# A change to a kernel

A Trainium2 kernel in raw Bass. Each change is traced through the code before it is run; then its result is given, and at the end why.

## The inputs

The reference program's inputs, by name, type and shape:

~~~text
x: float32 [2, 512, 128]
ctx_1024: float32 [2, 154, 128]
mask_BxS2_bk0: bool [2, 154]
mask_BxS_ik0: int32 [2, 512]
L0_xattn_Wq: float32 [32, 128]
L0_xattn_bq: float32 [32]
L0_xattn_Wk: float32 [32, 128]
L0_xattn_bk: float32 [32]
L0_xattn_Wo: float32 [128, 1024]
L0_xattn_bo: float32 [128]
L0_ffn_ln1_w: float32 [128]
L0_ffn_ln1_b: float32 [128]
L0_ffn_ln2_w: float32 [128]
L0_ffn_ln2_b: float32 [128]
L0_ffn_conv_w: float32 [128, 1, 3]
L0_ffn_attn_w: float32 [128, 384]
L0_ffn_proj_w: float32 [128, 128]
L0_ffn_router_w: float32 [128, 4]
L0_ffn_expert_wv: float32 [4, 128, 1024]
L0_ffn_expert_proj: float32 [4, 512, 128]
L1_xattn_Wq: float32 [128, 1024]
L1_xattn_Wkv: float32 [128, 2048]
L1_xattn_Wout: float32 [1024, 128]
L1_xattn_bout: float32 [128]
L1_ffn_Win: float32 [128, 64]
L1_ffn_bin_: float32 [64]
L1_ffn_W1: float32 [64, 16]
L1_ffn_b1: float32 [64, 16]
L1_ffn_W2: float32 [64, 16]
L1_ffn_b2: float32 [64]
L1_ffn_Wout: float32 [64, 128]
L1_ffn_bout: float32 [128]
~~~

## The kernel

This version passes the check below. Parts that the changes do not touch are left out, as marked.

~~~python
from contextlib import ExitStack
import numpy as np
import concourse.bass as bass
from concourse import mybir
F32 = mybir.dt.float32
BF16 = mybir.dt.bfloat16
I32 = mybir.dt.int32
U8 = mybir.dt.uint8
ALU = mybir.AluOpType
ACT = mybir.ActivationFunctionType
AX = mybir.AxisListType
P = 128
B, T, D = 2, 512, 128
QT = T // P
NT = B * QT
KEYS = 154
# ... lines 17 to 19 left out
HB, HDB = 16, 8
# ... lines 21 to 23 left out
UW = GH * KEYS
# ... lines 25 to 31 left out
LEAST = -3.0e38
# ... lines 33 to 36 left out
SPLIT = 9 * HDB
SHIFT = SPLIT + 3
HG = 4
(V_LN1W, V_LN1B, V_LN2W, V_LN2B, V_CONV, V_W1, V_B1, V_W2, V_BIN, V_B2, V_BQ, V_BK, V_HM) = (
    0, 1, 2, 3, 4, 7, 15, 23, 31, 32, 33, 34, 35)
V_N = 43
R_BO, R_BOUT1, R_BOUT2, R_RANK, R_N = 0, 1, 2, 3, 4
class Own:
    def __init__(self, eng, sem):
        self.eng, self.sem, self.n = eng, sem, 0
    def __call__(self, ins):
        ins.then_inc(self.sem, 1)
        self.n += 1
    def wait(self):
        self.eng.wait_ge(self.sem, self.n)
class Carve:
    def __init__(self, tensor):
        self.t, self.at = tensor, 0
    def f32(self, cols, rows=P):
        a = self.t[0:rows, self.at:self.at + cols]
        self.at += cols
        return a
    def bf16(self, cols, rows=P):
        return self.f32(cols // 2, rows).bitcast(BF16)
def program(nc, t_in, out):
    ctx = ExitStack()
    with ctx:
        def sb(name, shape, dt=F32):
            return ctx.enter_context(nc.sbuf_tensor(name, shape, dt))
        def sem(name):
            return ctx.enter_context(nc.semaphore(name))
        X = sb("X", [P, NT, D])
        U = sb("U", [P, NT, D])
        XN = sb("XN", [P, NT, D])
        XT = sb("XT", [P, B, T])
        HT = sb("HT", [P, B, T + 2])
        HC2 = sb("HC2", [P, B, T])
        vec = sb("vec", [P, V_N])
        rowv = sb("rowv", [P, R_N, D])
        cst = sb("cst", [P, 3, P])
        cstb = sb("cstb", [P, 3, P], BF16)
        cossin = sb("cossin", [P, 2, T])
        ctxT = sb("ctxT", [P, B, KPAD])
        ones = sb("ones", [P, P])
        onesb = sb("onesb", [P, P], BF16)
        maskx = sb("maskx", [P, NT], I32)
        rowbias = sb("rowbias", [P, NT])
        stats = sb("stats", [P, NT, 6])
        mv = sb("mv", [P, NT, 2])
        ve = sb("ve", [P, NT])
        rstd = sb("rstd", [P, NT])
        minus_half = sb("minus_half", [P, NT])
        mraw = sb("mraw", [P, 2, GH])
        umax = sb("umax", [P, 2, GH])
        usum = sb("usum", [P, 3, GH])
        urec = sb("urec", [P, 3, GH])
# ... lines 93 to 98 stand in the diff
        mx = sb("mx", [P, 2, NT])
        chosen = sb("chosen", [P, B, QT + 1, E], BF16)
        beforeb = sb("beforeb", [P, P], BF16)
        fullk = sb("fullk", [P, E, QT])
        slotk = sb("slotk", [P, SLOTS, E - 1])
        lower = sb("lower", [P, 2 * E, E * QT])
        over = sb("over", [P, E, QT])
        sums = sb("sums", [P, 2 * E, E * QT])
        place = sb("place", [P, 2 * E])
        rank = sb("rank", [P, 2, QT, E])
        posf = sb("posf", [P, QT])
        pos = sb("pos", [P, B, QT], I32)
        past = sb("past", [P, SLOTS, E - 1])
        slotw = sb("slotw", [P, SLOTS, E - 1])
        slot_ef = sb("slot_ef", [P, 1])
        slot_e = sb("slot_e", [P, B, 1], I32)
        zrow = sb("zrow", [P, D])
        rw = sb("rw", [P, E])
        rw2 = sb("rw2", [P, E])
        rwc = sb("rwc", [P, E])
        lbias = sb("lbias", [P, E])
        ln2b = sb("ln2b", [P, P])
        b2r = sb("b2r", [M1, P])
        wout2 = sb("wout2", [P, D])
        WW = sb("WW", [P, GH, D])
        win2 = sb("win2", [P, P])
        cbias = sb("cbias", [P, D])
        aqkv = sb("aqkv", [P, 5, P])
        projw = sb("projw", [P, D])
        kkC = sb("kkC", [P, B, HC * KEYS])
        vwCm = sb("vwCm", [P, B, HC * D])
        vwCr = sb("vwCr", [P, B, HC // 4, D])
        cw = sb("cw", [P, 7632])
        c = Carve(cw)
        wkC = c.f32(HC * HDC)
        wvC = c.f32(HC * HDC)
        wqT = c.f32(HC * HDC).rearrange("p (c d) -> p c d", c=8)
        woutZ = c.f32(HC * D).rearrange("p (c j o) -> p c j o", c=8, j=2)
        kz = c.f32(2 * 2 * B * KEYS).rearrange("p (r j n) -> p r j n", r=2, j=2)
        vT = c.f32(4 * B * KPAD).rearrange("p (r n) -> p r n", r=4)
        assert c.at <= 7632
        c = Carve(cw)
        vaug = c.f32(B * QT * HB * 32).rearrange("p (b t h m) -> p b t h m", b=B, t=QT, h=HB)
        yg = c.f32(4 * T).rearrange("p (g q) -> p g q", g=4)
        yn = c.f32(QT * D).rearrange("p (t d) -> p t d", t=QT)
        yT = c.f32(T).rearrange("p (t q) -> p t q", t=QT)
        BIGW = 22016
        big = sb("big", [P, BIGW])
        c = Carve(big)
        Pt = [c.f32(UW).rearrange("p (h k) -> p h k", h=GH) for _ in range(3)]
        PN = [c.f32(BLK * P) for _ in range(2)]
        PT = [c.f32(BLK * P).rearrange("p (n q) -> p n q", n=BLK) for _ in range(2)]
        K4 = c.f32(B * 2 * KEYS).rearrange("p (b j k) -> p b j k", b=B, j=2)
        Q4 = c.f32(B * T).rearrange("p (b t) -> p b t", b=B)
# ... lines 153 to 155 left out
        at = c.at
        wk4, wq4 = c.f32(P), c.f32(P)
        zeroA = big[:, at:c.at]
# ... lines 159 to 164 left out
        assert c.at <= BIGW, c.at
        c = Carve(big)
        ks, qs = [], []
        for b in range(B):
            ks.append(c.bf16(HB * T, SHIFT).rearrange("p (h t) -> p h t", h=HB))
            qs.append(c.bf16(HB * T, SHIFT).rearrange("p (h t) -> p h t", h=HB))
        P3 = c.bf16(2 * 3 * T).rearrange("p (s a t) -> p s a t", s=2, a=3)
        at = c.at
        qk = c.f32(2 * T).rearrange("p (s t) -> p s t", s=2)
        tsin = c.f32(2 * T).rearrange("p (s t) -> p s t", s=2)
        assert c.at <= at + 4 * T
        c.at = at
        PTb = c.f32(8 * T).rearrange("p (n q) -> p n q", n=8)
        assert c.at <= BIGW, c.at
# ... lines 179 to 181 left out
        assert c.at <= HB * T - E * FC * D
        c.at = HB * T - E * FC * D
        pj = c.f32(E * FC * D).rearrange("p (e f d) -> p e f d", e=E, f=FC)
        c.at = HB * T
# ... lines 186 to 188 left out
        assert c.at <= 2 * HB * T
        c.at = 2 * HB * T
        XS = c.f32(SLOTS * D).rearrange("p (s d) -> p s d", s=SLOTS)
        assert c.at <= BIGW, c.at
        XST = [HC2[:].rearrange("p b t -> p (b t)"), HT[:].rearrange("p b t -> p (b t)")]
        c = Carve(big)
        c.at = 3 * UW + 4 * BLK * P
# ... lines 196 to 198 left out
        assert c.at <= BIGW, c.at
        PS = ctx.enter_context(nc.psum_tensor("PS", [P, 8, 512], F32))
        scr_qk = nc.dram_tensor("scr_qk", (B, 2, SPLIT, HB, T), BF16, kind="Internal").ap()
# ... lines 202 to 265 left out
        s_mm, s_max = sem("s_mm"), sem("s_max")
        s1_mm, s1_max = sem("s1_mm"), sem("s1_max")
# ... lines 268 to 291 left out
        LN_BANK = 7
        R_AT, R_COLS = 64, (QT + 1) * E
        Q4_BANK = (2, 7)
        LN_B_BANK = (3, LN_BANK)
# ... lines 296 to 334 left out
        RING = []
# ... lines 336 to 338 left out
        def ring_bank(k):
            return 5 + k % 2
# ... lines 341 to 348 left out
        ident = cst[:, 0, :]
        identb, mask_qk, mask_kq = cstb[:, 0, :], cstb[:, 1, :], cstb[:, 2, :]
        block = ctx.enter_context(nc.Block())
        @block.sync
        def _(sp):
            i = t_in
            sp.dma_start(ctxT[:, :, 0:KEYS], i["ctxT"]).then_inc(ld_a, 16)
            sp.dma_start(cst[:], i["consts"]).then_inc(ld_cst, 16)
# ... lines 357 to 361 left out
            sp.dma_start(mask_words, i["mask_keys"].to_broadcast([P, B * KEYS // 4])).then_inc(ld_mask, 16)
            sp.dma_start(vec[:], i["vec"]).then_inc(ld_vec, 16)
            sp.dma_start(rowv[:], i["rows"].unsqueeze(0).to_broadcast([P, R_N, D])).then_inc(ld_rows, 16)
# ... lines 365 to 377 left out
            for b in range(B):
                sp.dma_start(scr_x[b].rearrange("(s p) d -> p s d", p=P),
                             zrow[:].unsqueeze(1).to_broadcast([P, SLOTS, D])).then_inc(slots_zeroed, 16)
# ... lines 381 to 385 left out
            for b in range(B):
                sp.dma_start(ks[b][SPLIT:SHIFT].rearrange("r h t -> r (h t)").rearrange("r (n p) -> r n p", p=P),
                             onesb[0:3].unsqueeze(1).to_broadcast([3, HB * T // P, P])).then_inc(ones_ready, 16)
            def store_maxima(c):
                b, g = divmod(c, HB // HG)
                sp.wait_ge(m_copied, c + 1)
                for a in range(3):
                    sp.dma_start(qs[b][SPLIT + a:SPLIT + a + 1, HG * g:HG * g + HG].rearrange("r h (t q) -> r (h t) q", q=P),
                                 nm3[HG * QT * a:HG * QT * (a + 1), c % 2]).then_inc(m_ready[c % 2], 16)
            for b in range(B):
                for a in range(3):
                    sp.wait_ge(part_ready[b], a + 1)
                    sp.dma_start(scr_qk[b, 1].rearrange("(x y d) h t -> y (d h) x t", x=3, y=3)[a],
                                 P3[:, 1, a, :].unsqueeze(1).to_broadcast([P, 3, T])).then_inc(scr_written[b], 16)
                    sp.dma_start(scr_qk[b, 0].rearrange("(x y d) h t -> x (d h) y t", x=3, y=3)[a],
                                 P3[:, 0, a, :].unsqueeze(1).to_broadcast([P, 3, T])).then_inc(scr_written[b], 16)
# ... lines 402 to 404 left out
                for g in range(HB // HG):
                    hs = slice(HG * g, HG * g + HG)
                    sp.dma_start(ks[b][0:SPLIT, hs, :], scr_qk[b, 1, :, hs, :]).then_inc(stack_ready[b][g], 16)
                    sp.dma_start(qs[b][0:SPLIT, hs, :], scr_qk[b, 0, :, hs, :]).then_inc(stack_ready[b][g], 16)
# ... lines 409 to 412 left out
            for b in range(B):
# ... lines 414 to 416 left out
                for part, (lo, hi) in enumerate(SLOT_PARTS):
# ... lines 418 to 421 left out
            for k, ((lo, hi), _) in enumerate(PIECES):
                sp.wait_ge(ffn_added, k + 1)
                sp.dma_start(out.rearrange("b (t p) d -> p (b t) d", p=P)[:, lo:hi, :], X[:, lo:hi, :]).then_inc(stored, 16)
            sp.wait_ge(stored, 16 * len(PIECES))
        @block.gpsimd
        def _(pool):
# ... lines 428 to 439 left out
            def unit_norms(st, between={}):
                for u in range(UNITS[st]):
# ... lines 442 to 446 left out
                    r = urec[:, u % 3, :].unsqueeze(2)
                    pn = PN[u % 2]
                    pool.tensor_tensor(pn[:, 0:GH * P].rearrange("p (h k) -> p h k", h=GH),
                                       Pt[u % 3][:, :, 0:KM], r.to_broadcast([P, GH, KM]), ALU.mult).then_inc(unit_norm[st], 1)
                    pool.tensor_tensor(pn[:, GH * P:BLK * P].rearrange("p (h k) -> p h k", h=GH)[:, :, 0:KR],
                                       Pt[u % 3][:, :, KM:KEYS], r.to_broadcast([P, GH, KR]), ALU.mult).then_inc(unit_norm[st], 1)
# ... lines 453 to 462 left out
            for r, base in enumerate((0, -1)):
# ... lines 464 to 473 left out
            def split_maxima(c):
                b, g = divmod(c, HB // HG)
                m = mB[:, b, HG * g:HG * g + HG, :].rearrange("p h t -> p (h t)")
                pool.wait_ge(s_max, min(M_CHUNK * (c + 1), M0))
                if c >= 2:
                    pool.wait_ge(s1_max, ring_done(c))
# ... lines 480 to 490 left out
            pool.tensor_tensor(qk, qk, tsin, ALU.add).then_inc(qk_ready, 1)
# ... lines 492 to 523 left out
            def apply_m(b):
                pool.wait_ge(ln_rstd["m"], b + 1)
                pool.wait_ge(v_ready, 3 * B)
                for n in range(QT * b, QT * b + QT):
                    pool.tensor_scalar(XN[:, n, :], U[:, n, :], mv[:, n, 0:1], rstd[:, n:n + 1],
                                       ALU.subtract, ALU.mult).then_inc(ln_norm["m"], 1)
# ... lines 530 to 553 left out
        def _(dve):
            own = Own(dve, own_dve)
            tile = lambda n: slice(n, n + 1)
            def ln_stats(name, src, b, ready, tiles=None):
# ... lines 558 to 566 left out
                dve.tensor_scalar(ve[:, s], mv[:, s, 1], EPS, None, ALU.add).then_inc(ln_var[name], 1)
            def ln_apply(name, src, dst, b, tiles=None):
                dve.wait_ge(ln_rstd[name], b + 1)
                for n in range(*(tiles or (b * QT, b * QT + QT))):
                    dve.tensor_scalar(dst[:, n, :], src[:, n, :], mv[:, n, 0:1], rstd[:, tile(n)],
                                      ALU.subtract, ALU.mult).then_inc(ln_norm[name], 1)
            def units_A(between={}):
# ... lines 574 to 576 left out
                for u in range(NT + 1):
                    if u < NT:
                        s = PS[:, 0:4, 0:2 * KEYS].rearrange("p g (j k) -> p g j k", j=2)
                        dve.wait_ge(scores_mm["A"], 4 * (u + 1))
                        own(dve.tensor_reduce(mraw[:, u % 2, :].rearrange("p (g j) -> p g j", j=2), s, AX.X, ALU.max))
# ... lines 582 to 584 left out
                        own(dve.tensor_scalar(umax[:, u % 2, :], mraw[:, u % 2, :], LEAST, None, ALU.max))
# ... lines 586 to 588 left out
                        for k in range(2):
                            m = umax[:, u % 2, 4 * k:4 * k + 4].rearrange("p (g j) -> p g j", j=2)
                            dve.scalar_tensor_tensor(
                                Pt[u % 3][:, 4 * k:4 * k + 4, :].rearrange("p (g j) k -> p g j k", j=2), s[:, 2 * k:2 * k + 2], LEAST,
                                m.unsqueeze(3).to_broadcast([P, 2, 2, KEYS]), ALU.max, ALU.subtract).then_inc(unit_shift["A"], 1)
# ... lines 594 to 599 left out
            def unit_maxima(u, bias):
                for k, (h0, h1) in enumerate(BANK_HEADS):
                    dve.wait_ge(scores_mm["C"], 3 * u + k + 1)
                    s = PS[:, score_bank("C", u) + k, 0:(h1 - h0) * KEYS].rearrange("p (h k) -> p h k", h=h1 - h0)
                    own(dve.tensor_reduce(mraw[:, u % 2, h0:h1], s, AX.X, ALU.max))
                own.wait()
                own(dve.tensor_scalar(umax[:, u % 2, :], mraw[:, u % 2, :], bias(u), None, ALU.add))
            def unit_shifts(u, bias):
# ... lines 608 to 611 left out
                for k, (h0, h1) in enumerate(BANK_HEADS):
                    s = PS[:, score_bank("C", u) + k, 0:(h1 - h0) * KEYS].rearrange("p (h k) -> p h k", h=h1 - h0)
                    dve.scalar_tensor_tensor(
                        Pt[u % 3][:, h0:h1, :], s, bias(u),
                        umax[:, u % 2, h0:h1].unsqueeze(2).to_broadcast([P, h1 - h0, KEYS]),
                        ALU.add, ALU.subtract).then_inc(unit_shift["C"], 1)
# ... lines 618 to 622 left out
                for u in range(1, n_u + 1):
                    if u >= 4 and (u - 4) % PER["C"] == PER["C"] - 1:
                        add_tile("C", (u - 4) // PER["C"])
                    if u < n_u:
                        unit_maxima(u, bias)
                    if u == 1:
                        own.wait()
                        unit_shifts(u, bias)
                        keep_slot(NS - 1)
                    unit_sums(u - 1)
                    if 1 < u < n_u:
                        own.wait()
                        unit_shifts(u, bias)
                    if u in between:
                        between[u]()
            def add_tile(st, n):
                dve.wait_ge(tile_mm[st], n + 1)
                dve.tensor_tensor(X[:, n, :], PS[:, OUT_BANK[st], 0:D], X[:, n, :], ALU.add).then_inc(tile_added[st], 1)
            for b in range(B):
                ln_stats("a", X, b, lambda: dve.wait_ge(ld_x[b], 16))
            ln_apply("a", X, XN, 0)
            dve.wait_ge(ld_cst, 16)
            own(dve.tensor_reduce(e4, ident.rearrange("p (g r) -> p r g", g=4)[:, ROW1, :], AX.X, ALU.add))
            dve.wait_ge(wq_mm, 1)
            dve.wait_ge(zeroed, Z_OWN)
            dve.tensor_copy(wq4_own, PS[:, 1, 0:HA * HDA].rearrange("p (g r) -> p g r", g=4)).then_inc(wq_ready, 1)
            dve.wait_ge(ld_own, 16 * 4)
            for g in range(4):
                r = slice(32 * g, 32 * g + 32)
                own(dve.tensor_copy(hm4[r], own4[r, 2 + 2 * g:4 + 2 * g]))
            own.wait()
            own(dve.tensor_scalar(s4, e4, -0.5, 0.5, ALU.mult, ALU.add))
            own(dve.tensor_scalar(r4, e4, NEG, None, ALU.mult))
            own.wait()
            dve.scalar_tensor_tensor(b4, own4[:, 0:1], s4, e4, ALU.mult, ALU.add).then_inc(s4_ready, 1)
            def keys_by_head():
                dve.wait_ge(k4_mm, 1)
                dve.wait_ge(ld_mask, 16)
                for j in range(2):
                    own(dve.tensor_scalar(K4[:, :, j, :], PS[:, 0, 0:B * KEYS].rearrange("p (b k) -> p b k", b=B),
                                          own4[:, 1:2], hm4[:, j:j + 1], ALU.add, ALU.mult))
                own.wait()
                for j in range(2):
                    dve.scalar_tensor_tensor(K4[:, :, j, :], masku, r4, K4[:, :, j, :], ALU.mult, ALU.add).then_inc(k4_ready, 1)
            def x_plus(b, row):
                s = slice(QT * b, QT * b + QT)
                own(dve.tensor_tensor(X[:, s, :], X[:, s, :], row.unsqueeze(1).to_broadcast([P, QT, D]), ALU.add))
                own.wait()
            def first_bias():
                dve.wait_ge(ld_rows, 32)
                x_plus(0, rowv[:, R_BO, :])
            def second_queries():
                dve.wait_ge(s4_ready, 1)
                dve.wait_ge(q4_mm, 2)
                dve.tensor_scalar(Q4[:, 1, :], PS[:, Q4_BANK[1], :], s4, b4, ALU.mult, ALU.add).then_inc(q4_ready, 1)
# ... lines 678 to 683 stand in the diff
                own(dve.tensor_scalar(rowbias[:], rowbias[:], -1.0, 1.0, ALU.mult, ALU.add))
                own.wait()
                own(dve.tensor_scalar(rowbias[:], rowbias[:], -MASK_NEG, None, ALU.mult))
            keys_by_head()
            ln_apply("a", X, XN, 1)
            dve.wait_ge(ln_norm["a"], NT)
            def ln_u_stats(b):
                ln_stats("u", X, b, lambda: dve.wait_ge(tile_added["A"], QT * b + QT))
            def ln_b_stats(b):
                ln_apply("u", X, U, b)
                ln_stats("b", U, b, lambda: dve.wait_ge(ln_norm["u"], QT * b + QT))
            def convolve(b):
                dve.wait_ge(ln_T["b"], b + 1)
                dve.wait_ge(zeroed, Z_ALL)
                h = HT[:, b, :]
                o = HC2[:, b, :]
                own(dve.tensor_scalar(o, h[:, 0:T], vec[:, V_CONV:V_CONV + 1], None, ALU.mult))
                own.wait()
                own(dve.scalar_tensor_tensor(o, h[:, 1:T + 1], vec[:, V_CONV + 1:V_CONV + 2], o, ALU.mult, ALU.add))
                own.wait()
                dve.scalar_tensor_tensor(o, h[:, 2:T + 2], vec[:, V_CONV + 2:V_CONV + 3], o,
                                         ALU.mult, ALU.add).then_inc(conv_ready, 1)
            def rotate(b):
                dve.wait_ge(ld_b, 64)
                for s in range(2):
                    dve.wait_ge(qkv_mm, 4 * b + 2 * s + 2)
                    dve.tensor_tensor(qk[:, s], PS[:, 3 + 2 * s, :], cossin[:, 0], ALU.mult).then_inc(qkv_read, 1)
                    dve.tensor_tensor(tsin[:, s], PS[:, 4 + 2 * s, :], cossin[:, 1], ALU.mult).then_inc(qkv_read, 1)
            def add_rotated():
                dve.wait_ge(qkv_read, 4)
                dve.tensor_tensor(qk, qk, tsin, ALU.add).then_inc(qk_ready, 1)
            def split_first():
                dve.wait_ge(qk_ready, 1)
                dve.tensor_copy(P3[:, :, 0, :], qk).then_inc(part_ready[0], 1)
                dve.wait_ge(part_ready[0], 1)
                own(dve.tensor_tensor(qk, qk, P3[:, :, 0, :], ALU.subtract))
                own.wait()
                dve.tensor_copy(P3[:, :, 1, :], qk).then_inc(part_ready[0], 1)
                dve.wait_ge(part_ready[0], 2)
                dve.tensor_tensor(P3[:, :, 2, :], qk, P3[:, :, 1, :], ALU.subtract).then_inc(part_ready[0], 1)
            units_A({0: first_bias, 1: second_queries, 2: lambda: x_plus(1, rowv[:, R_BO, :]), 3: bf16_constants, 4: row_biases,
                     NT - 1: lambda: ln_u_stats(0), NT: lambda: ln_b_stats(0)})
            ln_apply("b", U, XN, 0)
            add_tile("A", NT - 2)
            convolve(0)
            add_tile("A", NT - 1)
            ln_u_stats(1)
            rotate(0)
            add_rotated()
            split_first()
            ln_b_stats(1)
# ... lines 735 to 755 stand in the diff
                    dve.wait_ge(y_turned, g + 1)
                dve.tensor_copy(yg[:, g, :], PS[:, AV_BANK, :]).then_inc(yg_ready, 1)
            def normalise_group(b, g):
                n = QT * b + g
                dve.wait_ge(y_turned, n + 1)
                yv = PS[:, GROUP_BANK[b][g], :].rearrange("p (t j m) -> p t j m", t=QT, j=4)
                r = rB[:, n % 2, :].rearrange("p (t j) -> p t j", t=QT)
                own(dve.reciprocal(r.unsqueeze(3), yv[:, :, :, HDB:HDB + 1]))
                own.wait()
                if b:
                    dve.wait_ge(yT_mm, 1)
                dve.tensor_tensor(yn[:].rearrange("p t (h d) -> p t h d", h=HB)[:, :, 4 * g:4 * g + 4, :], yv[:, :, :, 0:HDB],
                                  r.unsqueeze(3).to_broadcast([P, QT, 4, HDB]), ALU.mult).then_inc(y_norm, 1)
            def add_attention(b):
                dve.wait_ge(proj_mm, b + 1)
                s = slice(QT * b, QT * b + QT)
                dve.tensor_tensor(U[:, s, :], PS[:, PROJ_BANK[b], :].rearrange("p (t d) -> p t d", t=QT), U[:, s, :],
                                  ALU.add).then_inc(attn_added, 1)
            def x_plus_u(b):
                s = slice(QT * b, QT * b + QT)
                own(dve.tensor_tensor(X[:, s, :], X[:, s, :], U[:, s, :], ALU.add))
                own.wait()
            def weigh_router():
                dve.wait_ge(ld_b, 64)
                dve.wait_ge(ld_vec, 16)
                dve.wait_ge(zeroed, Z_ALL)
                dve.tensor_scalar(rw2[:], rw[:], vec[:, V_LN2W:V_LN2W + 1], None, ALU.mult).then_inc(rw2_ready, 1)
                dve.tensor_scalar(ln2b[:], ones[:], vec[:, V_LN2B:V_LN2B + 1], None, ALU.mult).then_inc(rw2_ready, 1)
            def centre_router():
                dve.wait_ge(rw2_mm, 1)
                dve.wait_ge(rw2_ready, 2)
                dve.scalar_tensor_tensor(rwc[:], PS[:, LN_BANK, 0:E], -1.0 / D, rw2[:], ALU.mult, ALU.add).then_inc(rwc_ready, 1)
                dve.tensor_copy(lbias[:], PS[:, LN_BANK, E:2 * E]).then_inc(rwc_ready, 1)
            def route(b):
                s = slice(QT * b, QT * b + QT)
                dve.wait_ge(logit_mm, b + 1)
                L = PS[:, LOGIT_BANK[b], b * QT * E:(b + 1) * QT * E].rearrange("p (n e) -> p n e", e=E)
                dve.wait_ge(ln_rstd["m"], b + 1)
                dve.tensor_tensor(lg[:, 3, s], L, rstd[:, s].unsqueeze(2).to_broadcast([P, QT, E]), ALU.mult).then_inc(routed, 1)
                dve.wait_ge(routed, b + 1)
                own(dve.tensor_tensor(lg[:, 0, s], lg[:, 3, s], lbias[:].unsqueeze(1).to_broadcast([P, QT, E]), ALU.add))
                own.wait()
                own(dve.tensor_reduce(mx[:, 0, s], lg[:, 0, s], AX.X, ALU.max))
                own.wait()
                own(dve.tensor_tensor(lg[:, 1, s], lg[:, 0, s], mx[:, 0, s].unsqueeze(2).to_broadcast([P, QT, E]), ALU.is_equal))
                own.wait()
                own(dve.tensor_tensor(lg[:, 2, s], lg[:, 1, s],
                                      rowv[:, R_RANK, 0:QT * E].rearrange("p (n e) -> p n e", e=E), ALU.mult))
                own.wait()
                own(dve.tensor_reduce(mx[:, 1, s], lg[:, 2, s], AX.X, ALU.max))
                own.wait()
                dve.wait_ge(zeroed, Z_ALL)
                dve.tensor_tensor(chosen[:, b, 0:QT], lg[:, 2, s], mx[:, 1, s].unsqueeze(2).to_broadcast([P, QT, E]),
                                  ALU.is_equal).then_inc(chosen_ready, 1)
            def place_rows(b):
                dve.wait_ge(rank_mm, b + 1)
                R = PS[:, LOGIT_BANK[b], R_AT + b * R_COLS:R_AT + (b + 1) * R_COLS].rearrange("p (t e) -> p t e", e=E)
                own(dve.tensor_tensor(over[:], R[:, QT, :].unsqueeze(2).to_broadcast([P, E, QT]), fullk[:], ALU.is_gt))
                own.wait()
                own(dve.scalar_tensor_tensor(sums[:], lower[:], 0.0, over[:].rearrange("p e k -> p (e k)").unsqueeze(1).to_broadcast([P, 2 * E, E * QT]),
                                             ALU.is_lt, ALU.mult))
                own.wait()
                own(dve.tensor_reduce(place[:], sums[:], AX.X, ALU.add))
                own.wait()
                own(dve.scalar_tensor_tensor(rank[:, 0], place[:, 0:E].unsqueeze(1).to_broadcast([P, QT, E]), float(P), R[:, 0:QT, :],
                                             ALU.mult, ALU.add))
                own(dve.tensor_tensor(past[:], place[:, E:2 * E - 1].unsqueeze(1).to_broadcast([P, SLOTS, E - 1]),
                                      slotk[:], ALU.is_le))
                own.wait()
                own(dve.tensor_tensor(rank[:, 1], rank[:, 0], chosen[:, b, 0:QT], ALU.mult))
                own(dve.tensor_tensor(past[:], past[:], slotw[:], ALU.mult))
                own.wait()
                own(dve.tensor_reduce(posf[:], rank[:, 1], AX.X, ALU.add))
                own(dve.tensor_reduce(slot_ef[:], past[:].rearrange("p s e -> p (s e)"), AX.X, ALU.add))
# ... lines 830 to 832 left out
            def weigh_last():
                dve.wait_ge(ld_d, 64)
                for j in range(GH):
                    dve.tensor_scalar(WW[:, j, :], wout2[:], vec[:, V_W2 + j:V_W2 + j + 1], None, ALU.mult).then_inc(ww_ready, 1)
                dve.tensor_scalar(b2r[:], ones[0:M1, :], vec[0:M1, V_B2:V_B2 + 1], None, ALU.mult).then_inc(b2_ready, 1)
            def bias_last():
                dve.wait_ge(cb_mm, 1)
                dve.tensor_tensor(cbias[:], PS[:, LN_BANK, CB_AT:CB_AT + D], rowv[:, R_BOUT2, :], ALU.add).then_inc(cb_ready, 1)
# ... lines 841 to 843 left out
            def gates(n):
# ... lines 845 to 848 left out
                dve.tensor_tensor(G[:, n % 2], sg[:, n % 2], PS[:, 2 * (n % 2) + 1, :], ALU.mult).then_inc(g_ready, 1)
# ... lines 850 to 853 left out
            def add_experts(b):
                dve.wait_ge(gathered[b], 16 * QT)
                s = slice(QT * b, QT * b + QT)
                dve.tensor_tensor(X[:, s, :], X[:, s, :], XN[:, s, :], ALU.add).then_inc(moe_added, 1)
# ... lines 858 to 891 left out
            for n in range(NS):
# ... lines 893 to 905 left out
                elif n == N_LNC:
                    add_experts(0)
                    ln_stats("c", X, 0, lambda: dve.wait_ge(moe_added, 1))
                elif n == N_LNC + 1:
                    ln_apply("c", X, XN, 0)
# ... lines 911 to 913 left out
            def ln_c_stats():
                add_experts(1)
                ln_stats("c", X, 1, lambda: dve.wait_ge(moe_added, B))
            def ln_c_second():
                ln_apply("c", X, XN, 1)
                dve.wait_ge(ln_norm["c"], NT)
                x_plus(1, rowv[:, R_BOUT1, :])
            def ln_d_first():
                ln_apply("d", X, XN, 0)
# ... lines 923 to 925 left out
            units_C(row_bias, {
# ... lines 927 to 929 left out
                2 * QT + 3: lambda: ln_stats("d", X, 0, lambda: dve.wait_ge(tile_added["C"], QT)),
                2 * QT + 5: ln_d_first})
            def sum_inner(b, js):
# ... lines 933 to 935 left out
                for j in js:
                    n = (GH + 1) * b + j
                    w2 = vec[:, V_W2 + j:V_W2 + j + 1]
                    if j == J_JOIN:
                        dve.wait_ge(inner_ready, n)
                        part(dve.tensor_tensor(inner[:, 0, c], inner[:, 0, c], inner[:, 1, c], ALU.add))
                    dve.wait_ge(relu_ready, GH * b + j + 1)
                    o = inner[:, j % 2 if j < J_JOIN else 0, c]
                    if j < 2:
                        part(dve.tensor_scalar(o, RJ[:, j, c], w2, None, ALU.mult))
                    else:
                        dve.wait_ge(inner_ready, n - 1 if j < J_JOIN else n + 1)
                        part(dve.scalar_tensor_tensor(o, RJ[:, j, c], w2, o, ALU.mult, ALU.add))
            def add_last(pieces):
                for k in pieces:
                    (lo, hi), bank = PIECES[k]
                    dve.wait_ge(ffn_mm, k + 1)
                    dve.tensor_tensor(X[:, lo:hi, :], PS[:, bank, 0:(hi - lo) * D].rearrange("p (t d) -> p t d", d=D),
                                      X[:, lo:hi, :], ALU.add).then_inc(ffn_added, 1)
            add_tile("C", NT - 2)
            ln_stats("d", X, 1, lambda: dve.wait_ge(tile_added["C"], NT - 1), PARTS[1])
            sum_inner(0, range(1))
            ln_apply("d", X, XN, 1, PARTS[1])
            sum_inner(0, range(1, GH))
            add_tile("C", NT - 1)
            ln_stats("d", X, 2, lambda: dve.wait_ge(tile_added["C"], NT), PARTS[2])
            ln_apply("d", X, XN, 2, PARTS[2])
# ... lines 963 to 969 left out
        def _(act):
            def copy(dst, src, scale=1.0):
                return act.activation(dst, src, ACT.Copy, scale=scale)
            def ln_out(name, dst, w=None, bias=None, seqs=range(B)):
                for b in seqs:
                    act.wait_ge(ln_turned[name], b + 1)
                    bank = LN_B_BANK[b] if name == "b" else LN_BANK
                    if w is None:
                        copy(dst[:, b, :], PS[:, bank, :]).then_inc(ln_T[name], 1)
                    else:
                        act.activation(dst[:, b, :], PS[:, bank, :], ACT.Identity,
# ... lines 981 to 998 left out
            def copy_A(m0, m1):
                for m in range(m0, m1):
                    kind, b, k = PREA[m]
                    bank = 4 + m % 3
                    act.wait_ge(preA_mm, m + 1)
                    if kind == "vw":
                        copy(vwAm[:, b, 512 * k:512 * k + 512], PS[:, bank, :]).then_inc(preA_act, 1)
                    else:
                        copy(vwAr[:, b].rearrange("p g o -> p (g o)"), PS[:, bank, 0:2 * D]).then_inc(preA_act, 1)
# ... lines 1008 to 1011 left out
            def copy_C(n0, n1):
                for n in range(n0, n1):
                    kind, i, _ = PREC[n]
                    act.wait_ge(preC_mm, n + 1)
                    bank = fold_bank(n)
                    if kind == "k":
                        if n == 0:
                            act.wait_ge(zeroed, Z_ALL)
                        for j in range(2):
                            r = slice(64 * j, 64 * j + 64)
                            copy(kz[r, i % 2, j, :], PS[r, bank, 0:B * KEYS], float(HDC) ** -0.5).then_inc(preC_act, 1)
                    elif kind == "v":
                        copy(vT[:, i % 4, :], PS[:, bank, 0:B * KPAD]).then_inc(preC_act, 1)
                    elif kind == "kk":
                        copy(kkC[:, :, i * KEYS:(i + 1) * KEYS],
                             PS[:, bank, 0:B * KEYS].rearrange("p (b k) -> p b k", b=B)).then_inc(preC_act, 1)
                    elif kind == "vw":
                        g, b = i
                        copy(vwCm[:, b, 512 * g:512 * g + 512], PS[:, bank, :]).then_inc(preC_act, 1)
                    elif kind == "vr":
                        g, b = i
                        copy(vwCr[:, b, g, :], PS[:, bank, 0:D]).then_inc(preC_act, 1)
                    else:
                        copy(XN[:, QT * i:QT * i + QT, :].rearrange("p t d -> p (t d)"), PS[:, bank, :]).then_inc(preC_act, 1)
            x_t = t_in["x"].rearrange("b (t p) d -> p b t d", p=P)
            for b in range(B):
                act.dma_start(X[:, QT * b:QT * b + QT, :], x_t[:, b]).then_inc(ld_x[b], 16)
# ... lines 1039 to 1052 left out
            def values(b):
                v = vaug[:, b].rearrange("p t h m -> p (t h) m")
                copy(v[:, :, 0:HDB], XN[:, QT * b:QT * b + QT, :].rearrange("p t (h d) -> p (t h) d", h=HB)).then_inc(v_ready, 1)
                copy(v[:, :, HDB:HDB + 1], ones[:, 0:QT * HB].unsqueeze(2)).then_inc(v_ready, 1)
            def no_values(b):
                v = vaug[:, b].rearrange("p t h m -> p (t h) m")
                copy(v[:, :, HDB + 1:32], ones[:, 0:32 - HDB - 1].unsqueeze(1).to_broadcast([P, QT * HB, 32 - HDB - 1]),
# ... lines 1060 to 1175 left out
        def _(pe):
            def mm(o, lhsT, rhs, start=True, stop=True):
                return pe.matmul(o, lhsT, rhs, start=start, stop=stop)
            def hold_clock(bank, n):
                for _ in range(n):
                    mm(PS[:, bank, :].rearrange("p (a n) -> p a n", a=4), onesb[:],
                       onesb[:].unsqueeze(1).to_broadcast([P, 4, P]))
            def turn(name, src, seqs=range(B)):
                for b in seqs:
                    bank = LN_B_BANK[b] if name == "b" else LN_BANK
# ... lines 1186 to 1188 left out
                    for t in range(QT):
                        i = pe.transpose(PS[:, bank, t * P:t * P + P], src[:, QT * b + t, :], ident)
                    i.then_inc(ln_turned[name], 1)
            def weigh_values(st, v, vwm, vwr):
# ... lines 1193 to 1200 left out
                for k in range(BLK):
# ... lines 1202 to 1206 left out
                    i = mm(PS[:, OUT_BANK[st], 0:D], PT[v % 2][:, k, :], w,
# ... lines 1208 to 1229 left out
            def units_A(between):
                for u in range(NT + 3):
                    if u < NT:
# ... lines 1233 to 1236 left out
                        for g in range(4):
                            r = slice(32 * g, 32 * g + 32)
                            mm(PS[:, g, 0:2 * KEYS], Q4[r, b, t * P:t * P + P], K4[r, b]).then_inc(scores_mm["A"], 1)
# ... lines 1240 to 1248 left out
            def units_C(kk, vwm, vwr, between, scored):
                n_u, per = UNITS["C"], PER["C"]
                for u in range(1, n_u + 3):
                    if u < n_u:
# ... lines 1253 to 1256 left out
                        for k, (h0, h1) in enumerate(BANK_HEADS):
                            w = (h1 - h0) * KEYS
                            at = hg * UW + h0 * KEYS
# ... lines 1260 to 1264 left out
                            mm(o, XT[:, b, t * P:t * P + P], kk[:, b, at:at + w]).then_inc(scores_mm["C"], 1)
# ... lines 1266 to 1279 left out
            def fold_A(m0, m1):
                for m in range(m0, m1):
                    kind, b, k = PREA[m]
                    bank = 4 + m % 3
# ... lines 1284 to 1286 left out
                    if kind == "vw":
                        i = mm(PS[:, bank, :], ctxT[:, b, 0:KM], woT[:, 512 * k:512 * k + 512])
                    else:
                        for h in range(HA):
                            g, j = divmod(h, 4)
                            i = mm(PS[32 * j:32 * j + 32, bank, g * D:g * D + D], ctxT[:, b, KM:KPAD],
                                   woT[:, h * D:h * D + D])
                    i.then_inc(preA_mm, 1)
            def queries_A(b):
                pe.wait_ge(wq_ready, 1)
                pe.wait_ge(ln_T["a"], b + 1)
                mm(PS[:, Q4_BANK[b], :], wq4, XT[:, b, :]).then_inc(q4_mm, 1)
            def fold_C(n0, n1):
# ... lines 1300 to 1302 left out
                for n in range(n0, n1):
                    kind, i, _ = PREC[n]
                    bank = fold_bank(n)
# ... lines 1306 to 1321 left out
                    if kind == "k":
                        q = mm(PS[:, bank, 0:B * KEYS], wkC[:, i * P:i * P + P], ctxT[:, :, 0:KEYS])
                    elif kind == "v":
                        q = mm(PS[:, bank, 0:B * KPAD], wvC[:, i * P:i * P + P], ctxT[:])
                    elif kind == "kk":
                        q = mm(PS[:, bank, 0:B * KEYS], wqT[:, i // 2, :], kz[:, (i // 2) % 2, i % 2, :])
                    elif kind == "vw":
                        g, b = i
                        for c in range(2):
                            q = mm(PS[:, bank, 256 * c:256 * c + 256], vT[:, (2 * g + c) % 4, b * KPAD:b * KPAD + KM],
                                   woutZ[:, 2 * g + c])
                    elif kind == "vr":
                        g, b = i
                        for j in range(4):
                            c = 2 * g + j // 2
                            q = mm(PS[32 * j:32 * j + 32, bank, 0:D], vT[:, c % 4, b * KPAD + KM:b * KPAD + KPAD],
                                   woutZ[:, c, j % 2, :])
                    else:
                        pe.wait_ge(conv_ready, i + 1)
                        for t in range(QT):
                            q = mm(PS[:, bank, t * P:t * P + P], HC2[:, i, t * P:t * P + P], aqkv[:, 4, :])
                    q.then_inc(preC_mm, 1)
            pe.wait_ge(onesb_ready, 1)
            hold_clock(6, 15)
            pe.wait_ge(zeroed, Z_CTX)
            pe.wait_ge(ld_a, 32)
            mm(PS[:, 0, 0:B * KEYS], wk4, ctxT[:, :, 0:KEYS]).then_inc(k4_mm, 1)
            pe.wait_ge(ld_cst, 16)
            pe.wait_ge(ld_wq, 16)
            pe.transpose(PS[:, 1, 0:HA * HDA], wqA, ident[0:HA * HDA, 0:HA * HDA]).then_inc(wq_mm, 1)
            turn("a", XN, (0,))
            hold_clock(6, 1)
            queries_A(0)
            hold_clock(6, 2)
            pe.wait_ge(k4_ready, 2)
            def first_gap():
                fold_A(0, 2)
                turn("a", XN, (1,))
                fold_A(2, 3)
            def folds_A():
                fold_A(3, len(PREA))
                queries_A(1)
            def second_gap():
                turn("b", XN, (0,))
                fold_C(F_UNIT[0], F_UNIT[1])
            units_A({0: first_gap, 1: folds_A, NT: lambda: fold_C(0, F_UNIT[0]), NT + 1: second_gap})
            def queries_keys(b):
                pe.wait_ge(conv_ready, b + 1)
                if b:
                    pe.wait_ge(qkv_read, 4 * b)
                for s in range(4):
                    mm(PS[:, 3 + s, :], aqkv[:, s, :], HC2[:, b, :]).then_inc(qkv_mm, 1)
            pe.wait_ge(ld_b, 64)
            queries_keys(0)
            fold_C(F_UNIT[1], F_LN)
            turn("b", XN, (1,))
            fold_C(F_LN, F_QKV[1])
            queries_keys(1)
            fold_C(F_QKV[1], F_LATE)
            pe.wait_ge(preC_act, sum(j[2] for j in PREC[:F_LATE]))
            pe.wait_ge(qkv_read, 4 * B)
            pe.wait_ge(consts_ready, 2)
            def turn_maxima(c):
                pe.wait_ge(m_part, 3 * (c + 1))
                if c == 0:
                    pe.wait_ge(preC_act, sum(j[2] for j in PREC[:F_MAX - 1]))
                elif c == 1:
                    pe.wait_ge(preC_act, N_PREC)
                elif c == 2:
                    pe.wait_ge(rwc_ready, 2)
                elif c <= 5:
                    pe.wait_ge(y_norm, c - 2)
                elif c == 6:
                    pe.wait_ge(attn_added, 1)
                elif c == 7:
                    pe.wait_ge(routed, 1)
# ... lines 1398 to 1405 stand in the diff
                    pe.wait_ge(stack_ready[0][m // M_CHUNK], 32)
                if m >= 3:
                    pe.wait_ge(s_max, m - 2)
                for j in range(2):
                    i = scores_of(0, 2 * hp + j, qt, PS[:, first_bank(m) + j, 0:(qt + 1) * P])
                i.then_inc(s_mm, 1)
            def ring_scores(k):
                m, heads = RING[k]
                b, n = divmod(m, 32)
                hp, qt = divmod(n, QT)
                w = (qt + 1) * P
                if n % M_CHUNK == 0:
                    pe.wait_ge(stack_ready[b][n // M_CHUNK], 32)
                if k < 2:
                    pe.wait_ge(s_max, M0)
                else:
                    pe.wait_ge(s1_max, k - 1)
                for at, j in enumerate(heads):
                    i = scores_of(b, 2 * hp + j, qt, PS[:, ring_bank(k), at * w:at * w + w])
                i.then_inc(s1_mm, 1)
            late = F_LATE
            for m in range(M0):
                scores_for_maximum(m)
                if m >= 2 and late < len(PREC):
                    fold_C(late, late + 1)
                    late += 1
                if late == F_MAX:
                    turn_maxima(0)
            def outputs(s):
                bg, kt = divmod(s, QT)
                b, g = divmod(bg, 4)
                if s < 16:
                    pe.wait_ge(st_masked, 2 * s + 2)
                else:
                    pe.wait_ge(st_exp, 2 * s + 2)
                if s == 0:
                    pe.wait_ge(v_ready, 3)
                    pe.wait_ge(preC_act, N_PREC)
                elif s == 16:
                    pe.wait_ge(v_ready, 3 * B)
                if kt == 0 and bg:
                    pe.wait_ge(yg_ready, bg)
                for j in range(4):
                    i = mm(PS[32 * j:32 * j + 32, AV_BANK, kt * P:T], vaug[:, b, kt, 4 * g + j, :],
                           PTb[:, 4 * ((s + 1) % 2) + j, 0:T - kt * P], start=kt == 0, stop=kt == QT - 1)
                i.then_inc(av_step, 1)
            def turn_group(b, g):
                pe.wait_ge(yg_ready, 4 * b + g + 1)
                if b:
                    if g < 2:
                        pe.wait_ge(s1_max, len(RING))
                    else:
                        pe.wait_ge(y_norm, 4 + g - 1)
                else:
                    pe.wait_ge(m_copied, g + 3)
                for qt in range(QT):
                    i = pe.transpose(PS[:, GROUP_BANK[b][g], qt * P:qt * P + P], yg[:, g, qt * P:qt * P + P], ident)
                i.then_inc(y_turned, 1)
            def turn_normalised(b):
# ... lines 1465 to 1468 left out
                for qt in range(QT):
                    i = pe.transpose(PS[:, LN_BANK, qt * P:qt * P + P], yn[:, qt], ident)
                i.then_inc(yT_mm, 1)
            def project_outputs(b):
                pe.wait_ge(yT_ready, b + 1)
                for qt in range(QT):
                    i = mm(PS[:, PROJ_BANK[b], qt * P:qt * P + P], yT[:, qt], projw[:])
                i.then_inc(proj_mm, 1)
            def sum_router():
                pe.wait_ge(rw2_ready, 2)
                mm(PS[:, LN_BANK, 0:E], ones[:], rw2[:])
                mm(PS[:, LN_BANK, E:2 * E], ln2b[:], rw[:]).then_inc(rw2_mm, 1)
# ... lines 1481 to 1487 left out
            def logits(b):
                pe.wait_ge(ln_T["m"], b + 1)
                pe.wait_ge(rwc_ready, 2)
                for t in range(QT):
                    n = QT * b + t
                    i = mm(PS[:, LOGIT_BANK[b], n * E:n * E + E], XT[:, b, t * P:t * P + P], rwc[:])
                i.then_inc(logit_mm, 1)
            def rank_rows(b):
                pe.wait_ge(chosen_ready, b + 1)
                R = PS[:, LOGIT_BANK[b], R_AT + b * R_COLS:R_AT + (b + 1) * R_COLS].rearrange("p (t e) -> p t e", e=E)
                mm(R, beforeb[:], chosen[:, b], stop=False)
                for t in range(QT):
                    i = mm(R[:, t + 1:, :], onesb[:], chosen[:, b, t:t + 1, :].to_broadcast([P, QT - t, E]),
# ... lines 1501 to 1519 left out
            for s in range(2 * 16):
# ... lines 1521 to 1527 left out
                for pair in range(2):
                    if s >= 1:
                        pe.wait_ge(st_exp, 2 * (s - 1) + pair + 1)
                    else:
                        pe.wait_ge(s_max, M0 - 2 + pair)
                    for j in range(2):
                        h = 4 * g + 2 * pair + j
                        o = PS[:, 2 * pair + j, 0:w]
                        i = mm(o, ks[b][:, h, kt * P:kt * P + P], qs[b][:, h, kt * P:T], stop=b == 0)
                        if b:
                            i = mm(o[:, 0:P], identb, mask_kq, start=False)
# ... lines 1539 to 1559 left out
                elif s == S_CB:
                    pe.wait_ge(b2_ready, 1)
                    pe.wait_ge(placed, 1)
                    mm(PS[:, LN_BANK, CB_AT:CB_AT + D], b2r[:], wout2[0:M1, :]).then_inc(cb_mm, 1)
# ... lines 1564 to 1575 left out
            def hidden(n, half, bank):
                b, i = divmod(n, SLOTS)
                x = XST[b][:, i * P:i * P + P]
                for f in range(FC):
                    w = WS[:, n % 2, half * FF + f * P:half * FF + f * P + P]
                    q = mm(PS[:, bank, f * P:f * P + P], w, x)
                return q
            def gate_half(n):
                b, i = divmod(n, SLOTS)
                for part, (lo, _) in enumerate(SLOT_PARTS):
# ... lines 1586 to 1594 left out
            def project(n):
# ... lines 1596 to 1604 left out
                for f in range(FC):
                    i = mm(PS[:, y_bank(n), 0:D], G[:, n % 2, f * P:f * P + P],
                           pj_flat[:, bass.ds(slot_of[n] * (FC * D) + f * D, D)], start=f == 0, stop=f == FC - 1)
                i.then_inc(moe_mm, 1)
            def first_scores():
                pe.wait_ge(ln_T["c"], 1)
                pe.wait_ge(y_ready, NS - 3)
                for k, (h0, h1) in enumerate(BANK_HEADS):
                    mm(PS[:, score_bank("C", 0) + k, 0:(h1 - h0) * KEYS], XT[:, 0, 0:P],
# ... lines 1614 to 1648 left out
            def inner_input(b):
# ... lines 1650 to 1653 left out
                mm(PS[:, S_BANK[b], 0:(hi - lo) * P], win2[:],
                   XT[:].rearrange("p b t -> p (b t)")[:, lo * P:hi * P]).then_inc(s_in_mm, 1)
            def last_outputs(b):
                pe.wait_ge(inner_ready, (GH + 1) * (b + 1))
                for k in SUM_PIECES[b]:
                    (lo, hi), bank = PIECES[k]
                    for t in range(lo, hi):
                        i = mm(PS[:, bank, (t - lo) * P:(t - lo) * P + P], inner[:, 0, t * P:t * P + P], wout2[:])
# ... lines 1662 to 1667 left out
            def direct_outputs(b, js):
                (lo, hi), bank = PIECES[DIRECT[b]]
                for j in js:
                    pe.wait_ge(relu_ready, GH * b + j + 1)
                    i = mm(PS[:, bank, 0:D], RJ[:, j, lo * P:hi * P], WW[:, j, :], start=j == 0, stop=j == GH - 1)
# ... lines 1673 to 1690 left out
def _consts():
    i = np.arange(P)
    later = i[None, :] > i[:, None]
    return np.ascontiguousarray(np.stack([np.eye(P), np.where(later, NEG, 0.0), np.where(later.T, NEG, 0.0)], 1), np.float32)
# ... lines 1695 to 1739 left out
~~~

## The check

Each version is built for the chip and then run in the instruction-level simulator with its race detector on. The run must end, and the outputs must be finite and agree with the reference within bounds. A version can fail by a data race, a semaphore race, a deadlock, NaN or inf, wrong values, a read of memory that it has not written, or a refusal by the build. The simulator fills memory that was never written with NaN and refuses most reads of bytes that still belong to an earlier tile.

## Change 1, to the kernel above

~~~diff
--- before.py
+++ after.py
@@ -93,6 +93,7 @@
         mB = sb("mB", [P, B, HB, QT])
         mp = sb("mp", [P, 2, 3, HG * QT], BF16)
         mr = sb("mr", [P, HG * QT])
+        later = sb("later", [P, T], BF16)
         nm3 = sb("nm3", [3 * HG * QT, 2, P], BF16)
         rB = sb("rB", [P, 2, HB])
         lg = sb("lg", [P, 4, NT, E])
@@ -678,6 +679,9 @@
             def bf16_constants():
                 dve.tensor_scalar(beforeb[:], cst[:, 1, :], 0.0, None, ALU.is_lt).then_inc(consts_ready, 1)
                 dve.tensor_copy(cstb[:], cst[:]).then_inc(consts_ready, 1)
+                own(dve.tensor_copy(later[:, T - P:T], cst[:, 1, :]))
+                own(dve.tensor_scalar(later[:, 0:T - P].rearrange("p (n k) -> p n k", k=P),
+                                      cst[:, 0, :].unsqueeze(1).to_broadcast([P, QT - 1, P]), 0.0, None, ALU.mult))
             def row_biases():
                 own(dve.tensor_copy(rowbias[:], maskx[:]))
                 own.wait()
@@ -735,21 +739,26 @@
             ln_apply("b", U, XN, 1)
             convolve(1)
             rotate(1)
+            def masked_maximum(b, h, qt, scores):
+                w = (qt + 1) * P
+                return dve.tensor_tensor_reduce(scores, scores, later[:, T - w:T], -1.0, -LEAST, ALU.add, ALU.min,
+                                                mB[:, b, h, qt:qt + 1])
             def maximum(m):
                 hp, qt = divmod(m, QT)
                 bank = first_bank(m)
                 dve.wait_ge(s_mm, m + 1)
-                dve.tensor_reduce(mB[:, 0, 2 * hp:2 * hp + 2, qt], PS[:, bank:bank + 2, 0:(qt + 1) * P],
-                                  AX.X, ALU.max, negate=True).then_inc(s_max, 1)
+                for j in range(2):
+                    i = masked_maximum(0, 2 * hp + j, qt, PS[:, bank + j, 0:(qt + 1) * P])
+                i.then_inc(s_max, 1)
             def ring_maximum(k):
                 m, heads = RING[k]
                 b, n = divmod(m, 32)
                 hp, qt = divmod(n, QT)
-                h, w = 2 * hp + heads[0], (qt + 1) * P
+                w = (qt + 1) * P
                 dve.wait_ge(s1_mm, k + 1)
-                dve.tensor_reduce(mB[:, b, h:h + len(heads), qt],
-                                  PS[:, ring_bank(k), 0:len(heads) * w].rearrange("p (j w) -> p j w", w=w),
-                                  AX.X, ALU.max, negate=True).then_inc(s1_max, 1)
+                for at, j in enumerate(heads):
+                    i = masked_maximum(b, 2 * hp + j, qt, PS[:, ring_bank(k), at * w:at * w + w])
+                i.then_inc(s1_max, 1)
             def copy_outputs(b, g):
                 dve.wait_ge(av_step, QT * (4 * b + g + 1))
                 if b:
@@ -1398,8 +1407,7 @@
                 mm(PS[0:3 * HG * QT, LN_BANK, M_AT:M_AT + P], mp[:, c % 2].rearrange("p a n -> p (a n)"), identb).then_inc(m_turned, 1)
             def scores_of(b, h, qt, o):
                 w = (qt + 1) * P
-                mm(o, qs[b][0:SPLIT, h, qt * P:w], ks[b][0:SPLIT, h, 0:w], stop=False)
-                return mm(o[:, w - P:w], identb, mask_qk, start=False)
+                return mm(o, qs[b][0:SPLIT, h, qt * P:w], ks[b][0:SPLIT, h, 0:w])
             def scores_for_maximum(m):
                 hp, qt = divmod(m, QT)
                 if m % M_CHUNK == 0:
~~~

### Trace

1. The hunks, in order.
- Hunk 1 adds SBUF tensor `later`, `[P, T]` BF16, 1024 bytes per partition.
- Hunk 2 adds two `own(...)` DVE writes in `bf16_constants`: `later[:, 384:512]` from `cst[:, 1, :]`, and `later[:, 0:384]` as `cst[:, 0, :]` times 0.
- Hunk 3 replaces the `tensor_reduce` in `maximum` and `ring_maximum` by one `tensor_tensor_reduce` per head, which writes PSUM `scores` in place and one column of `mB`. `s_max` and `s1_max` are incremented only on the last head.
- Hunk 4 removes the `identb`/`mask_qk` matmul from `scores_of` and closes the first matmul with the default `stop=True`.

2. Does the space still fit? The unseen sizes follow from `assert c.at <= 7632`. With HC*HDC = 1024, HC = 16 and KPAD = 160, the sum is 3*1024 + 2048 + 1232 + 1280 = 7632.
- `X`, `U`, `XN` take 12288; `XT`, `HT`, `HC2` take 12304; together 24592.
- `vec`, `rowv`, `cst`, `cstb`, `cossin`, `ctxT`, `ones`, `onesb` take 10668, giving 35260.
- Seven 512-byte tensors, `WW` 4096 and `aqkv` 2560 give 45500.
- `kkC` 19712, `vwCm` 16384 and `vwCr` 4096 give 85692.
- `cw` 30528 and `big` 88064 give 204284.
- The small ones, with E = 4 and SLOTS = 7 (`XST` holds at most 8 slots), come to about 4.7 KB, giving about 209.0 KB.

Adding 1024 gives about 210050. The Trainium skill (SBUF page) puts the usable space at about 208 KiB, which is 212992 bytes. Roughly 2.9 KB remains, so this closes unless left-out lines allocate more.

3. Who writes `later` before it is read? `units_A` calls `bf16_constants` at key 3, after `dve.wait_ge(ld_cst, 16)` on the same engine. The columns written are 384:512 and 0:384 (three blocks of 128, `QT - 1` = 3), so all 512 are written. Both writes increment `own_dve`. `row_biases` at key 4 contains `own.wait()`, whose count includes both. The first `maximum` comes long after. The same-engine read-after-write hazard is therefore covered by a real semaphore wait.

4. Do the new `own` increments disturb the counts? `Own` counts `self.n` while the code is generated, so each later `own.wait()` includes them. Both new writes go to disjoint columns, and neither reads the other. `consts_ready` still rises by 2, which is what `pe.wait_ge(consts_ready, 2)` needs. This closes.

5. Is the mask the same one? `_consts` puts NEG in slot 1 where column > row. The removed matmul added `identb.T @ mask_qk`, that is `cstb[:, 1, :]`, to `o[:, w - P:w]`.
- qt = 0: w = 128, slice `later[:, 384:512]`, the triangle only.
- qt = 2: w = 384, slice 128:512, with 256 zeros and then the triangle.
- qt = 3: w = 512, the whole tensor.

The triangle lands on the last P columns each time, rounded to bf16 as in `cstb`. The zeros come from a finite identity times 0, so no NaN appears.

6. Is the sign right? The old result was the negated maximum. With scale -1.0, add and min, the element is -(s + mask) and the fold is min from `-LEAST` = 3.0e38, which gives -max(s + mask). A masked element becomes large and positive and loses the min. The diagonal is always unmasked. Reading the arguments as scale and then initial value is the only sensible reading of the call. The printed lines do not define it, so a small doubt remains.

7. Are the operands legal? `scores` is fp32 PSUM as input and output, and `later` is bf16 in SBUF. The Trainium skill (PSUM page) allows VectorE one tensor input from PSUM and requires 4-byte writes; both hold. The accumulator `mB[:, b, h, qt:qt + 1]` is `[P, 1]` fp32 in SBUF. Both shapes are `[P, w]`, at most one 2 KiB bank. Input and output coincide exactly at unit step, so an element is written only after its own read. The 2-port split does not apply with two tensor inputs.

8. Do ring indices agree with PE? `ring_scores` writes head j at `at * w:at * w + w` for `at, j in enumerate(heads)`. `ring_maximum` reads the same columns and writes `mB[:, b, 2 * hp + j]`. Formerly the range started at `2 * hp + heads[0]`, so the heads match.

9. DVE now writes PSUM. Can PE meet those writes? PE waits `s_max >= m - 2` before item m: item 3 waits for 1 and so follows maximum 0, and a middle item 17 waits for 15. The ring waits `s1_max >= k - 1` with two banks: k = 2 waits for 1, so bank 5 is free from k = 0. The transposed scores at s = 0 wait for `M0 - 2 + pair`. `first_bank` is left out, but the same counts guarded the old reads, and the new writes end before the same increments. The counts stay at one per item.

10. Is the first head's instruction covered by an increment on the second? Item m issues head 0 with no increment and head 1 with `s_max`. The pool reads both `mB` columns after `pool.wait_ge(s_max, min(M_CHUNK * (c + 1), M0))`, and PE reuses both banks. Other printed DVE writes each increment something, as in `weigh_last` with `ww_ready` per step. The Trainium skill (PSUM page) calls VectorE's queue strict FIFO, and the vector page says a following op does not start until the pipeline drains, but warns that an op which is not held starts earlier and that the drain is no visibility fence for a read by the same engine. The consumer here is another engine waiting for the completion of a later, equally long instruction with its own accumulator read. Its completion comes after head 0's last write as long as the one datapath retires in order. No page states in-order retirement for VectorE in the words used for matmuls, so a strict detector could report it. This is the weak place.

11. Does head 1 depend on head 0? No: the `mB` columns differ, and the PSUM columns or banks differ. Both read `later`, which nobody rewrites.

12. Does the removed matmul leave something unclosed? `scores_of` returns a matmul with start and stop, and its callers attach `s_mm` and `s1_mm` to the last one. Every column 0:w is written with start, so written-bits left from earlier use, and DVE data in the bank, are overwritten. `mask_qk` loses its reader here; `identb` and `mask_kq` are still used by the output scores. Those go to fresh banks through their own matmuls and never read the masked PSUM data.

13. Weighing. Values, indices, space, initialisation and bank reuse close. The riskiest new access is head 0's `mB` and PSUM write, covered only by `i.then_inc(s_max, 1)` on head 1; the FIFO of the one vector datapath closes it in the likely reading. If it fails, a data race comes first, and next a refusal of `tensor_tensor_reduce` by the build. The forecast is a pass.

Verdict before the run: it passes the check (chance of passing: 64 in 100).

### Result

The version passed the check. It also gave the right result on a Trainium2 chip.

## Why change 1 passed

A near version failed with a data race:

~~~text
RaceCondition: Single-core race (core 0)
WRITE(masked) without proper synchronization with prior op WRITE(masked) which is DVE instruction #169, but this WRITE is only synchronized with DVE instructions through #168.
Prior Instruction I-834 : DVE TENSOR_TENSOR_REDUCE_ADD_MIN wait:S[s_mm]>=1 out=[dt.bfloat16@masked_set:[[512, 128], [1, 128]], dt.float32@mB_set:[[128, 128], [1, 1]]] in=[dt.float32@PS_set+1024:[[4096, 128], [1, 128]], dt.bfloat16@later_set+384:[[512, 128], [1, 128]], 300000000000000000000000000000000000000, -1] isa_opcode=174 verify=True op_name=TENSOR_TENSOR_REDUCE_ADD_MIN rd1_en=True subdim=0 shape=CustomDveShape.TTSS imm2=0.0 row=1 perf_max=0 stateful=False 
[cut]
~~~

From that version to this one:

~~~diff
--- before.py
+++ after.py
@@ -95,5 +95,4 @@
         mr = sb("mr", [P, HG * QT])
         later = sb("later", [P, T], BF16)
-        masked = sb("masked", [P, T], BF16)
         nm3 = sb("nm3", [3 * HG * QT, 2, P], BF16)
         rB = sb("rB", [P, 2, HB])
@@ -743,5 +742,5 @@
             def masked_maximum(b, h, qt, scores):
                 w = (qt + 1) * P
-                return dve.tensor_tensor_reduce(masked[:, 0:w], scores, later[:, T - w:T], -1.0, -LEAST, ALU.add, ALU.min,
+                return dve.tensor_tensor_reduce(scores, scores, later[:, T - w:T], -1.0, -LEAST, ALU.add, ALU.min,
                                                 mB[:, b, h, qt:qt + 1])
             def maximum(m):
~~~

The riskiest part is two `tensor_tensor_reduce` instructions back to back on DVE with no wait between them. They are safe because no byte written by one is written or read by the other. `return dve.tensor_tensor_reduce(scores, scores, ...)` puts each elementwise result over its own input: `PS[:, bank + j, ...]` in `maximum`, `at * w:at * w + w` in `ring_maximum`. Each accumulator gets its own `mB` column. When PE refills a bank for a later maximum, `pe.wait_ge(s_max, m - 2)`, `pe.wait_ge(s_max, M0)` or `pe.wait_ge(s1_max, k - 1)` comes first, and DVE then waits on `s_mm` or `s1_mm`, so the next DVE write there is ordered too.

The near version sent every elementwise result to `masked[:, 0:w]`. The message names the prior writer: the instruction with `wait:S[s_mm]>=1`, DVE #169, whose output is `masked_set`. The later `WRITE(masked)` is synchronised only through #168. Its instruction is not printed; likely it is head 1 of the same item. The rule comes from the message: queue order on DVE does not order two writes of the same bytes, a wait or an explicit drain must.

Head 0 has no increment of its own. The pass shows that the checker lets the later increment on head 1 cover it for PE and Pool.

The trace in hindsight. The forecast was right. Step 11 decided it: the `mB` columns differ and "the PSUM columns or banks differ", so the pair needs no wait. It did not say that a shared output would race.

Step 12 is false in "Those go to fresh banks": the output scores go to `PS[:, 2 * pair + j, 0:w]`, banks 0 to 3, and the message puts the near version's first item at element 1024, bank 2. The wait on `s_max` and the starting matmul protect them.

The sum in step 2 recounts to about 210052 bytes, but E = 4, SLOTS = 7 and HC = 16 were inferred. Step 6 guessed the argument meaning; step 9 lacked `first_bank`. The result does not confirm those sizes, but it settles that the space fits, that the arguments mean what step 6 took them to mean, that no bank is reused too early and, for the checker, step 10's doubt about head 0's missing increment.

To carry over. When one DVE instruction is split into several with no wait between them, check that all their outputs, including an elementwise result nobody reads, are disjoint, and that the final increment is on the last of them.
